# A change to a kernel

A Trainium2 kernel in raw Bass. Each change is traced through the code before it is run; then its result is given, and at the end why.

## The inputs

From the reference program:

~~~python
kernel_name = 'mk_gnn_preln_d4_gnn_r16_1abbb4'
~~~

The reference program's inputs, by name, type and shape:

~~~text
x: float32 [3125, 128]
src: int32 [100000]
dst: int32 [100000]
edge_attr_64: float32 [100000, 64]
edge_weight: float32 [100000]
L0_gnn_W: float32 [3, 128, 128]
L0_gnn_a_src: float32 [3, 128]
L0_gnn_a_dst: float32 [3, 128]
L0_gnn_b: float32 [3, 128]
L1_gnn_mW1: float32 [320, 128]
L1_gnn_mb1: float32 [128]
L1_gnn_mW2: float32 [128, 128]
L1_gnn_mb2: float32 [128]
L1_gnn_mW3: float32 [128, 128]
L1_gnn_mb3: float32 [128]
L1_gnn_uW1: float32 [256, 128]
L1_gnn_ub1: float32 [128]
L1_gnn_uW2: float32 [128, 128]
L1_gnn_ub2: float32 [128]
L1_gnn_gamma: float32 [128]
L1_gnn_beta: float32 [128]
L2_gnn_Wl0: float32 [128, 128]
L2_gnn_bl0: float32 [128]
L2_gnn_Wr0: float32 [128, 128]
L2_gnn_br0: float32 [128]
L2_gnn_att0: float32 [4, 32]
L2_gnn_bias0: float32 [128]
L2_gnn_g0: float32 [128]
L2_gnn_b0: float32 [128]
L2_gnn_Wl1: float32 [128, 128]
L2_gnn_bl1: float32 [128]
L2_gnn_Wr1: float32 [128, 128]
L2_gnn_br1: float32 [128]
L2_gnn_att1: float32 [4, 32]
L2_gnn_bias1: float32 [128]
L2_gnn_g1: float32 [128]
L2_gnn_b1: float32 [128]
L3_gnn_W1: float32 [128, 128]
L3_gnn_b1: float32 [128]
L3_gnn_g1: float32 [128]
L3_gnn_be1: float32 [128]
L3_gnn_W2: float32 [128, 128]
L3_gnn_b2: float32 [128]
L3_gnn_g2: float32 [128]
L3_gnn_be2: float32 [128]
~~~

## The kernel

This version passes the check below. Parts that the changes do not touch are left out, as marked.

~~~python
import concourse.bass as bass
from concourse import mybir
from contextlib import ExitStack, contextmanager
F32 = mybir.dt.float32
I32 = mybir.dt.int32
BF16 = mybir.dt.bfloat16
ALU = mybir.AluOpType
ACT = mybir.ActivationFunctionType
AX = mybir.AxisListType
N = 3125
E = 100000
D = 128
P = 128
BN = 128
NB = (N + BN - 1) // BN
NODES = NB * BN
REST = N - (NB - 1) * BN
CELLS = NB
TG = 4
GE = TG * P
NG = (E + NB * (GE - 1)) // GE
SLOTS = NG * GE
ET = 784
# ... lines 24 to 29 left out
SC_T = 8
RING = 8
HEADS = 4
HD = D // HEADS
EPS = 1e-5
PARTS = 3
BIG = float(2 ** 100)
OUTSIDE = -1048576.0
COLUMNS = NG * TG
COLUMN_PARTS = [min(P, COLUMNS - n) for n in range(0, COLUMNS, P)]
# ... lines 40 to 52 left out
    def sb(name, shape, dt=F32):
        return ctx.enter_context(nc.sbuf_tensor(f"{name}_{nc.next_id()}", shape, dt))
# ... lines 55 to 59 left out
    def step(ins):
        count[0] += 1
        ins.then_inc(sem, 1)
        eng.wait_ge(sem, count[0])
        return count[0]
    return step
def wait(eng, sem, value):
    if not isinstance(value, int) or value > 0:
        eng.wait_ge(sem, value)
def group_at(i, r):
    return i + r // RING, r % RING
def pipeline(nc, eng, c, depth, step):
    def blocks(g, n):
        if c is None:
            return [None] * n
        _, values = nc.values_load_multi_w_load_instructions(
            c.gblk[0:1, bass.ds(g, n)], engines=[eng.engine], min_val=0, max_val=NB - 1,
            skip_runtime_bounds_check_because="the sort counts the blocks that end before a group, NB - 1 at most")
        return values
    def plain(s, b, at):
        return [(*divmod(s + d, RING), b[s + d - at]) if 0 <= s + d < NG else None for d in range(depth)]
    b = blocks(0, depth)
    for s in range(1 - depth, 1):
        step(plain(s, b, 0))
    turns = (NG - depth) // RING
    with eng.Fori(0, turns) as i:
        b = blocks(RING * i + 1, RING + depth - 1)
        for j in range(1, RING + 1):
            step([(*group_at(i, j + d), b[j - 1 + d]) for d in range(depth)])
    last = RING * turns + 1
    b = blocks(last, NG - last)
    for s in range(last, NG):
        step(plain(s, b, last))
def sort_edges(nc, c, src, dst, w, ea, recs):
    with ExitStack() as ctx:
        sb, pb = buffers(nc, ctx)
# ... lines 96 to 98 left out
        before = sb("before", [CELLS, ET + 1, NB])
# ... lines 100 to 110 left out
        sb, pb = buffers(nc, ctx)
# ... lines 112 to 227 left out
def scatter_records(nc, c, ea, recs, vals, meta, iota32, before, base, gend):
    BATCHES = ET // SC_T
    with ExitStack() as ctx:
        sb, pb = buffers(nc, ctx)
        hot = [sb(f"hot{k}", [P, SC_T, 2, 32], BF16) for k in range(2)]
        hott = [sb(f"hott{k}", [64, SC_T * P], BF16) for k in range(2)]
# ... lines 234 to 243 left out
        prior = [sb(f"prior{k}", [P, SC_T]) for k in range(2)]
        recb = [sb(f"recb{k}", [P, SC_T, REC]) for k in range(2)]
        idxb = [sb(f"idxb{k}", [P, SC_T], I32) for k in range(2)]
# ... lines 247 to 253 left out
        with phase(nc, "consts", "hot_ready", "turned", "hott_out", "same_ready", "prior_ready", "ranked", "owned", "prior_out",
# ... lines 255 to 258 left out
            with nc.Block() as block:
                @block.sync
                def _(sp):
                    def load(i, k, last):
                        n = 2 * i + k
                        sp.wait_ge(scattered[k], i * (16 * SC_T))
                        at = bass.ds(n * SC_T, SC_T)
                        sp.dma_start(recb[k][0:112, :, 0:EF], head[0:112, at, :]).then_inc(ea_in[k], 16)
                        sp.dma_start(recb[k][112:P - 1, :, 0:EF], head[112:P - 1, at, :]).then_inc(ea_in[k], 16)
                        if last:
                            sp.dma_start(recb[k][P - 1:P, :, 0:EF], tail[:, at, :]).then_inc(ea_in[k], 16)
# ... lines 270 to 402 left out
def load_meta(nc, c, recs):
    parts = COLUMN_PARTS
    with ExitStack() as ctx:
        sb, pb = buffers(nc, ctx)
# ... lines 407 to 409 left out
        with phase(nc, "rows_in0", "rows_in1", "picked", "turned", "src_out", "dst_out", "consts") as \
                (in0, in1, picked, turned, src_out, dst_out, consts):
            rows_in = (in0, in1)
            with nc.Block() as block:
# ... lines 414 to 432 left out
                def _(act):
                    for n, rows in enumerate(parts):
# ... lines 435 to 438 left out
                        act.activation(wcols, ps[n % 2][:, 2, 0:rows], ACT.Copy).then_inc(src_out, 1)
# ... lines 440 to 464 left out
        sb, pb = buffers(nc, ctx)
# ... lines 466 to 469 left out
        at = sb("at", [P, PAIRS])
# ... lines 471 to 477 left out
        firsts = nc.dram_tensor(f"firsts_{nc.next_id()}", (NB * CELLS + 1, 1), I32, kind="Internal").ap()
# ... lines 479 to 546 left out
def spread_pairs(nc, c):
    with ExitStack() as ctx:
        sb, pb = buffers(nc, ctx)
        pick = [sb(f"pick{k}", [P, len(COLUMN_PARTS), 512]) for k in range(2)]
        mine = sb("mine", [P, len(COLUMN_PARTS)])
# ... lines 552 to 594 left out
def dense_tiles(nc, c, counts, weights):
    BATCHES = PAIRS // PB
    with ExitStack() as ctx:
        sb, pb = buffers(nc, ctx)
# ... lines 599 to 609 left out
        with phase(nc, "consts", "hots", "hot_ready", "opened", "paired", "cleared", "copied", "begun",
# ... lines 611 to 613 left out
            with nc.Block() as block:
                @block.gpsimd
                def _(g):
# ... lines 617 to 621 left out
                    g.memset(half[:, :], BIG / 2).then_inc(consts, 1)
# ... lines 623 to 625 left out
                    with g.Fori(0, NB) as b:
                        for r in range(CELLS // RUN):
                            g.wait_ge(logged[r], b + 1)
                            g.wait_ge(logs_out[r], b * 16)
                            g.sem_inc(begun, 1)
                            g.tensor_tensor(none[r][:, :, :], logs[r][:, :, :], far[r][:, :, :], ALU.subtract).then_inc(masked[r], 1)
                @block.vector
                def _(ve):
                    ve.wait_ge(consts, 6)
                    def heat(n, k):
                        ve.wait_ge(paired, (n - 1) * PB)
                        at = bass.ds(n * PB, PB)
                        for m in range(5):
                            value = c.pair[:, m, at].rearrange("p (a j) -> p a j", j=2).unsqueeze(2).to_broadcast([P, PB // 2, P, 2])
                            if m < 2:
                                ve.tensor_tensor(hot[k][:, m, :, :, :], iotan[:, :, :].unsqueeze(1).to_broadcast([P, PB // 2, P, 2]), value, ALU.is_equal).then_inc(hots, 1)
                            else:
                                if m == 2:
                                    ve.wait_ge(hots, 2 * n + 2)
                                ins = ve.tensor_tensor(hot[k][:, m, :, :, :], hot[k][:, 1, :, :, :], value, ALU.mult)
                        ins.then_inc(hot_ready, 1)
                    for n in range(2):
                        at = slice(n * PB, (n + 1) * PB)
                        for m in range(5):
                            value = c.pair[:, m, at].rearrange("p (a j) -> p a j", j=2).unsqueeze(2).to_broadcast([P, PB // 2, P, 2])
                            if m < 2:
                                ve.tensor_tensor(hot[n][:, m, :, :, :], iotan[:, :, :].unsqueeze(1).to_broadcast([P, PB // 2, P, 2]), value, ALU.is_equal).then_inc(hots, 1)
                            else:
                                if m == 2:
                                    ve.wait_ge(hots, 2 * n + 2)
# ... lines 656 to 661 left out
                def _(pe):
# ... lines 663 to 669 left out
                    with pe.Fori(0, BATCHES // 2) as i:
                        for k in range(2):
                            n = 2 * i + k
                            _, turn = nc.values_load_multi_w_load_instructions(
                                c.turn[0:1, bass.ds(n * PB, PB)], engines=[pe.engine], min_val=0, max_val=2 * SLOT - 2,
                                skip_runtime_bounds_check_because="the place of a cell among two runs")
# ... lines 676 to 679 left out
                            pe.sem_inc(begun, 1)
# ... lines 681 to 690 left out
                def _(act):
                    act.wait_ge(consts, 6)
                    act.wait_ge(opened, 1)
                    def clear(r, k, at):
                        act.activation(ps[:, k * SLOT:k * SLOT + RUN, :].rearrange("p q f -> p (q f)"),
                                       band[:, at, :, :].rearrange("p q a f -> p (q a f)"), ACT.Copy).then_inc(cleared, 1)
# ... lines 697 to 700 left out
                    def row(b, parity):
                        for r in range(CELLS // RUN):
# ... lines 703 to 708 left out
                            act.activation(both[r][:, :, :, :].rearrange("p q a f -> p (q a f)"),
                                           ps[:, k * SLOT:k * SLOT + RUN, :].rearrange("p q f -> p (q f)"), ACT.Copy).then_inc(copied, 1)
# ... lines 711 to 735 left out
def normalise(nc, c, x, out, relu=True, scale=None, shift=None, add_to=None, elu=False):
    with ExitStack() as ctx:
        sb, pb = buffers(nc, ctx)
# ... lines 739 to 745 left out
        rows = sb("ln_rows", [BN, 2, D])
        with phase(nc, "v", "rows_in", "var_ready", "std_ready", "coef_ready", "normed", "exped", "pre") as \
# ... lines 748 to 751 left out
            with nc.Block() as block:
                @block.sync
                def _(sp):
                    if not plain:
                        sp.dma_start(rows[:, 0, :], scale.partition_broadcast(BN)).then_inc(rows_in, 16)
                        sp.dma_start(rows[:, 1, :], shift.partition_broadcast(BN)).then_inc(rows_in, 16)
# ... lines 758 to 770 left out
                def _(ve):
# ... lines 772 to 784 left out
                    if not plain:
                        ve.wait_ge(rows_in, 32)
# ... lines 787 to 802 left out
def linear(nc, c, terms, width, out, addend=None, func=None, table=None, table_cols=None, row_scale=None):
    with ExitStack() as ctx:
        sb, pb = buffers(nc, ctx)
# ... lines 806 to 809 left out
        with phase(nc, "turned", "turned_out", "summed", "added", "applied", "stored") as \
                (turned, turned_out, summed, added, applied, stored):
            with nc.Block() as block:
# ... lines 813 to 842 left out
                def _(ve):
                    for b in range(NB):
# ... lines 845 to 847 left out
                        elif row_scale is not None:
                            ins = ve.tensor_scalar(out[:, b, 0:width], po[b % 2][:, 0:width], row_scale(b), None, ALU.mult)
# ... lines 850 to 852 left out
                @block.sync
                def _(sp):
                    if table is not None:
                        sp.wait_ge(added, NB)
# ... lines 857 to 867 stand in the diff
                                 in_offset=bass.IndirectOffsetOnAxis(ap=idxb[r][:, k:k + 1], axis=0)) \
                .then_inc(rows_in[r], 16)
    for r in range(RING):
        gather(0, r)
    with g.Fori(1, NG // RING) as i:
        for r in range(RING):
            gather(i, r)
    for r in range(NG % RING):
        gather(NG // RING, r)
def next_idx(act, c, idxb, idx_ready, rows_in, i, r):
    act.wait_ge(rows_in[r], (i + 1) * (16 * TG))
    act.activation(idxb[r][:, :], c.idx[:, bass.ds(RING * i + r + RING, 1), :], ACT.Copy).then_inc(idx_ready, 1)
def first_idx(act, c, idxb, idx_ready):
    for r in range(RING):
        act.activation(idxb[r][:, :], c.idx[:, r, :], ACT.Copy).then_inc(idx_ready, 1)
# ... lines 883 to 887 left out
def one_hot(ve, c, out, g, weight=None):
# ... lines 889 to 897 left out
def gat_pass(nc, c, counts):
# ... lines 899 to 904 left out
    with ExitStack() as ctx:
        sb, pb = buffers(nc, ctx)
# ... lines 907 to 914 left out
        ps_acc = [pb(f"ps_acc{k}", [P, 512]) for k in range(2)]
        width = lambda g: min(TURN, NB - g * TURN)
        with phase(nc, "logs_in0", "logs_in1", "told", "srow_a", "srow_v", "d8_ready", "bent_ready", "y_ready", "top_ready", "low_ready",
# ... lines 918 to 927 left out
            with nc.Block() as block:
                @block.sync
                def _(sp):
                    for b in range(NB):
                        wait(sp, top_ready, b - 1)
                        sp.dma_start(logs[b % 2][:, :], counts[b * P:(b + 1) * P, :]).then_inc(logs_in[b % 2], 16)
                @block.tensor
                def _(pe):
# ... lines 936 to 944 left out
                    def add_up(n):
                        b, g = divmod(n, GROUPS)
                        wait_out(pe, n)
                        if g == 0:
                            wait(pe, acc_done, b - 1)
# ... lines 950 to 973 left out
                def _(act):
                    for g in range(0, GROUPS, 2):
                        act.wait_ge(told, g + 1)
                        act.activation(srow[:, g * TURN * P:(g * TURN + width(g)) * P],
                                       ps_t[g % 4][:, 0:width(g), :].rearrange("p t f -> p (t f)"), ACT.Copy).then_inc(srow_a, 1)
# ... lines 979 to 985 left out
                    def weigh(b):
                        act.wait_ge(low_ready, b + 1)
                        act.activation(y[b % SPAN][:, :], y[b % SPAN][:, :], ACT.Exp, bias=low[b % 2][:, 0:1],
                                       accum_out=c.acc[:, b, D:D + 1]).then_inc(exped, 1)
# ... lines 990 to 992 left out
                    for b in range(NB):
                        for g in range(0, GROUPS, 2):
                            move(act, b * GROUPS + g, lambda to, of: act.activation(to, of, ACT.Copy)).then_inc(out_a, 1)
# ... lines 996 to 1000 left out
                def _(ve):
                    ve.tensor_scalar(d8[:, :], c.rows[:, :, D + 1], 1 - SLOPE, None, ALU.mult).then_inc(d8_ready, 1)
# ... lines 1003 to 1012 left out
                    def score(b):
# ... lines 1014 to 1020 left out
                        ve.tensor_scalar(low[b % 2][:, :], top[b % 2][:, :], -1.0, None, ALU.mult).then_inc(low_ready, 1)
                    def keep(b):
                        ve.wait_ge(summed, (b + 1) * GROUPS)
                        ve.tensor_copy(c.acc[:, b, 0:D], ps_acc[b % 2][:, 0:D]).then_inc(acc_done, 1)
# ... lines 1025 to 1040 left out
        sb, pb = buffers(nc, ctx)
# ... lines 1042 to 1070 left out
        sb, pb = buffers(nc, ctx)
# ... lines 1072 to 1118 left out
def load_rows(nc, pairs):
    with phase(nc, "loaded") as (loaded,):
        with nc.Block() as block:
            @block.sync
            def _(sp):
                for dst, src in pairs:
                    sp.dma_start(dst, src).then_inc(loaded, 16)
                sp.wait_ge(loaded, 16 * len(pairs))
MA = D + 2
def mlp_pass(nc, c, table, recs, w1, b1, w2, b2, hots, hotts):
    with ExitStack() as ctx:
        sb, pb = buffers(nc, ctx)
        rows = [sb(f"rows{r}", [P, TG, D]) for r in range(RING)]
        feat = [sb(f"feat{r}", [P, TG, EF]) for r in range(RING)]
        idxb = [sb(f"idxb{r}", [P, TG], I32) for r in range(RING)]
        hot = [sb(f"hot{r}", [P, TG, BN]) for r in range(RING)]
        dist = sb("dist", [BN, GE])
        hott = [sb(f"hott{k}", [BN, GE], BF16) for k in range(4)]
# ... lines 1137 to 1148 left out
        ps_acc = [pb(f"ps_acc{k}", [BN, 512]) for k in range(2)]
        rv = recs.rearrange("(g k p) f -> p g k f", p=P, k=TG)
        with phase(nc, "idx_ready", "in0", "in1", "in2", "in3", "in4", "in5", "in6", "in7", "feat0", "feat1", "feat2", "feat3", "feat4", "feat5", "feat6", "feat7", "w_in", "ones_set",
                   "hot_ready", "tgt_ready", "dist_ready", "hott_ready", "featt_ready", "featt_out",
                   "sum1", "gelu1", "sum2", "biased", "wcol", "gelu2", "agg_done", "acc_done", "begun",
                   "hst0", "hst1", "hst2", "hst3", "hst4", "hst5", "hst6", "hst7", "tst0", "tst1", "tst2", "tst3") as \
                (idx_ready, in0, in1, in2, in3, in4, in5, in6, in7, feat0, feat1, feat2, feat3, feat4, feat5, feat6, feat7, w_in, ones_set,
                 hot_ready, tgt_ready, dist_ready, hott_ready, featt_ready, featt_out,
                 sum1, gelu1, sum2, biased, wcol, gelu2, agg_done, acc_done, begun,
                 hst0, hst1, hst2, hst3, hst4, hst5, hst6, hst7, tst0, tst1, tst2, tst3):
            hot_stored, hott_stored = (hst0, hst1, hst2, hst3, hst4, hst5, hst6, hst7), (tst0, tst1, tst2, tst3)
            rows_in, feat_in = (in0, in1, in2, in3, in4, in5, in6, in7), (feat0, feat1, feat2, feat3, feat4, feat5, feat6, feat7)
# ... lines 1161 to 1167 stand in the diff
                    sp.dma_start(w2s[:, :], w2).then_inc(w_in, 16)
                    with nc.allow_non_contiguous_dma("one column"):
                        sp.dma_start(b1c[:, :], b1.rearrange("(f a) -> f a", a=1)).then_inc(w_in, 16)
                    sp.dma_start(b2r[:, 0, :], b2.partition_broadcast(P)).then_inc(w_in, 16)
                    def load(i, r):
                        wait(sp, featt_ready, RING * i + r - RING + 1)
                        sp.dma_start(feat[r][:, :, :], rv[:, bass.ds(RING * i + r, 1), :, 0:EF] if not isinstance(i, int)
                                     else rv[:, RING * i + r, :, 0:EF]).then_inc(feat_in[r], 16)
                    def store(i, r):
                        n = RING * i + r
                        at = bass.ds(n, 1)
                        sp.wait_ge(hot_ready, n + 1)
                        sp.sem_inc(begun, 1)
                        sp.dma_start(hots[:, at, :].rearrange("p o f -> p (o f)"), hot[r][:, :, :].rearrange("p q n -> p (q n)")) \
                            .then_inc(hot_stored[r], 16)
                        sp.wait_ge(hott_ready, n + 1)
                        sp.sem_inc(begun, 1)
                        sp.dma_start(hotts[:, at, :].rearrange("p o f -> p (o f)"), hott[r % 4][:, :]).then_inc(hott_stored[r % 4], 16)
# ... lines 1186 to 1202 left out
                def _(pe):
                    pe.wait_ge(w_in, 64)
                    pe.wait_ge(ones_set, 2)
                    def step(stages):
                        last, mid, first = stages
                        if last:
                            i, r, _ = last
                            g, k = RING * i + r, r % 2
                            pe.wait_ge(gelu1, g + 1)
                            wait(pe, biased, g - 1)
                            for q in range(TG):
                                ins = pe.matmul(ps_2[k][:, q, :], g1[k][:, q * P:(q + 1) * P], w2s[:, :],
                                                start=True, stop=True)
                            ins.then_inc(sum2, 1)
                        if mid:
                            i, r, b = mid
                            mg, mk = RING * i + r, r % 2
                            pe.wait_ge(hott_ready, mg + 1)
                            wait(pe, gelu1, mg - 1)
                            for m in range(PARTS):
                                pe.matmul(ps_1[mk][:, :], c.mine[:, bass.ds(b, 1), m, :].rearrange("p a f -> p (a f)"),
                                          hott[r % 4][:, :], start=m == 0, stop=False)
                            pe.wait_ge(featt_out, mg + 1)
                            pe.matmul(ps_1[mk][:, :], w1c[:, :], featt[mk][:, :], start=False, stop=False)
                            pe.wait_ge(rows_in[r], (i + 1) * (16 * TG))
                            for q in range(TG):
                                ins = pe.matmul(ps_1[mk][:, q * P:(q + 1) * P], rows[r][:, q, :], c.ident[:, :],
                                                is_transpose=True, start=False, stop=q == TG - 1)
                            ins.then_inc(sum1, 1)
                        if first:
                            i, r, _ = first
                            fg = RING * i + r
                            wait(pe, dist_ready, fg)
                            spread_targets(pe, c, ps_tgt, fg).then_inc(tgt_ready, 1)
                            pe.wait_ge(feat_in[r], (i + 1) * 16)
                            wait(pe, featt_out, fg)
                            pe.sem_inc(begun, 1)
                            for q in range(TG):
                                ins = pe.transpose(ps_featt[0:EF, q * P:(q + 1) * P], feat[r][:, q, :], c.ident[:, :])
                            ins.then_inc(featt_ready, 1)
                        if last:
                            i, r, _ = last
                            pe.wait_ge(gelu2, g + 1)
                            pe.wait_ge(wcol, g + 1)
                            wait(pe, acc_done, g - 1)
                            for q in range(TG):
                                ins = pe.matmul(ps_acc[k][:, 0:MA], hot[r][:, q, :], g2[k][:, q, :],
                                                start=q == 0, stop=q == TG - 1)
                            ins.then_inc(agg_done, 1)
                    pipeline(nc, pe, c, 3, step)
                @block.vector
                def _(ve):
# ... lines 1255 to 1257 left out
                    def step(stages):
                        last, _, first = stages
                        if last:
                            i, r, b = last
                            g, k = RING * i + r, r % 2
                            wait(ve, agg_done, g - 1)
                            ve.tensor_scalar(g2[k][:, :, D + 1], c.wgt[:, bass.ds(g, 1), :], 1.0, None, ALU.mult) \
                                .then_inc(wcol, 1)
                            ve.wait_ge(sum2, g + 1)
                            wait(ve, gelu2, g)
                            ve.tensor_tensor(u2[:, :, :], ps_2[k][:, :, :], b2r[:, :, :].to_broadcast([P, TG, D]), ALU.add) \
                                .then_inc(biased, 1)
                        if first:
                            i, r, _ = first
                            fg, fk = RING * i + r, r % 2
                            wait(ve, hot_stored[r], 16 * i)
                            one_hot(ve, c, hot[r], fg).then_inc(hot_ready, 1)
                            ve.wait_ge(featt_ready, fg + 1)
                            wait(ve, sum1, fg - 1)
                            ve.tensor_copy(featt[fk][:, :], ps_featt[0:EF, :]).then_inc(featt_out, 1)
                        if last:
                            ve.wait_ge(agg_done, g + 1)
                            wait(ve, acc_done, g)
                            ve.tensor_tensor(c.acc[:, bass.ds(b, 1), 0:MA], c.acc[:, bass.ds(b, 1), 0:MA],
                                             ps_acc[k][:, 0:MA].unsqueeze(1), ALU.add).then_inc(acc_done, 1)
                    pipeline(nc, ve, c, 3, step)
                @block.scalar
                def _(act):
                    act.wait_ge(w_in, 64)
                    first_idx(act, c, idxb, idx_ready)
                    def step(stages):
                        last, mid, first = stages
                        if last:
                            i, r, _ = last
                            g, k = RING * i + r, r % 2
# ... lines 1293 to 1305 stand in the diff
                            act.wait_ge(tgt_ready, g + 1)
                            wait(act, hott_ready, g)
                            act.activation(dist[:, :], ps_tgt[0:BN, :], ACT.Abs, bias=c.minus_p[0:BN, :]).then_inc(dist_ready, 1)
                            act.wait_ge(dist_ready, g + 1)
                            wait(act, sum1, g - 3)
                            wait(act, hott_stored[r % 4], 16 * (2 * i + r // 4))
                            act.activation(hott[r % 4][:, :], dist[:, :], ACT.Relu, bias=c.ones[0:BN, 0:1], scale=-1.0) \
                                .then_inc(hott_ready, 1)
                    pipeline(nc, act, None, 3, step)
HW = HD + 1
TW = HEADS * HW + HEADS
DIG = 16
DIGITS = ((0, 5, 3, 4), (4, 3, 3, 4), (8, 0, 7, 8))
def mask_tables(nc, c):
    SC = TG * HEADS
    CUT = SC + HEADS
    with ExitStack() as ctx:
        sb, pb = buffers(nc, ctx)
# ... lines 1324 to 1330 left out
        with phase(nc, "v", "consts", "sel_set", "blk_ready", "told", "even") as (v, consts, sel_set, blk_ready, told, even):
            with nc.Block() as block:
# ... lines 1333 to 1355 left out
                def _(ve):
                    step = chained(ve, v)
                    ve.tensor_copy(blk[:, :], c.gblk[:, :]).then_inc(blk_ready, 1)
                    step(ve.tensor_copy(low[:, :, :], c.dlo[:, :, :]))
                    ve.wait_ge(consts, 1)
                    for k, (at, shift, cap, values) in enumerate(DIGITS):
                        step(ve.tensor_scalar(digit_i[k][:, :, :], low[:, :, :], shift, cap, ALU.arith_shift_right, ALU.bitwise_and))
                        step(ve.tensor_copy(digit_f[k][:, :, :], digit_i[k][:, :, :]))
                        step(ve.tensor_tensor(c.digits[:, :, :, at:at + values].rearrange("p g q j -> p (g q) j"),
                                              iota8[:, 0:values].unsqueeze(1).to_broadcast([P, NG * TG, values]),
                                              digit_f[k][:, :, :].rearrange("p g q -> p (g q)").unsqueeze(2).to_broadcast([P, NG * TG, values]),
                                              ALU.is_equal))
                    ve.wait_ge(told, 1)
# ... lines 1369 to 1380 stand in the diff
        SC = TG * HEADS
        CUT = SC + HEADS
        rows = [sb(f"rows{r}", [P, TG, TW]) for r in range(RING)]
        idxb = [sb(f"idxb{r}", [P, TG], I32) for r in range(RING)]
        hot = [sb(f"hot{r}", [P, TG, BN]) for r in range(RING)]
        hott = [sb(f"hott{r}", [BN, GE], BF16) for r in range(RING)]
        sc = [sb(f"sc{r}", [P, CUT]) for r in range(RING)]
        bent = [sb(f"bent{k}", [D, GE]) for k in range(2)]
        parts = [sb(f"parts{k}", [P, P], BF16) for k in range(2)]
        res = sb("res", [P, CUT])
        srow = sb("srow", [P, P], BF16)
        gtop = sb("gtop", [BN, HEADS])
        there = sb("there", [P, SC])
        t = [sb(f"t{k}", [P, CUT]) for k in range(4)]
# ... lines 1395 to 1400 stand in the diff
        ps_e = pb("ps_e", [D, 512])
        ps_sc = pb("ps_sc", [P, 512])
        ps_srow = pb("ps_srow", [P, 1024], BF16)
        ps_top = [pb(f"ps_top{k}", [BN, 512]) for k in range(TOPS)]
        ps_node = pb("ps_node", [P, 512])
        ps_acc = pb("ps_acc", [BN, 512])
        with phase(nc, "idx_ready", "in0", "in1", "in2", "in3", "in4", "in5", "in6", "in7",
# ... lines 1408 to 1442 stand in the diff
                    ve.wait_ge(att_set, 1)
# ... lines 1444 to 1457 stand in the diff
                            wait(ve, agg_done, g - 1)
                            ve.tensor_tensor(val[k][:, :, :, :],
                                             rows[r][:, :, 0:HEADS * HW].rearrange("p q (f h) -> p q f h", h=HEADS),
# ... lines 1461 to 1468 stand in the diff
                            wi, wr, _ = weights
                            wg = RING * wi + wr
                            ve.wait_ge(at_edges, wg + 1)
                            ve.tensor_reduce(there[:, :].rearrange("p (q h) -> p q h", q=TG),
                                             ps_node[:, 0:PARTS * SC].rearrange("p (q m h) -> p q h m", q=TG, m=PARTS),
                                             AX.X, ALU.add).then_inc(summed, 1)
                            ve.wait_ge(summed, wg + 1)
                            ve.tensor_tensor(t[wr % 4][:, 0:SC], sc[wr][:, 0:SC], there[:, :], ALU.subtract).then_inc(t_ready, 1)
                        if score:
# ... lines 1478 to 1480 left out
                            ve.tensor_tensor(sc[sr][:, 0:SC].rearrange("p (q h) -> p q h", q=TG),
                                             ps_sc[:, 0:SC].rearrange("p (q h) -> p q h", q=TG),
                                             rows[sr][:, :, HEADS * HW:TW], ALU.add).then_inc(sc_out, 1)
                        if maxima:
# ... lines 1485 to 1487 left out
                            reset = c.reset[:, bass.ds(mg, 1)]
# ... lines 1489 to 1495 left out
                        if score or merge:
# ... lines 1497 to 1499 left out
                            hi, mid, lo = (parts[ck][:, m * CUT:(m + 1) * CUT] for m in range(PARTS))
                            ve.wait_ge(hi_out, n + 1)
                            wait(ve, lo_out, n)
                            ve.tensor_tensor(res[:, :], sc[cr][:, :], hi, ALU.subtract).then_inc(res_ready, 1)
                        if maxima:
                            top(1)
                        if score or merge:
                            ve.wait_ge(mid_out, n + 1)
                            ve.tensor_tensor(lo, res[:, :], mid, ALU.subtract).then_inc(lo_out, 1)
                        if maxima:
                            top(2)
# ... lines 1511 to 1519 stand in the diff
                            ve.scalar_tensor_tensor(new, last, reset, gtop[:, :], ALU.add, ALU.max).then_inc(newtop, 1)
# ... lines 1521 to 1527 stand in the diff
                    first_idx(act, c, idxb, idx_ready)
                    def step(stages):
                        sums, weights, merge, maxima, score, edges = stages
                        if maxima:
                            mg = RING * maxima[0] + maxima[1]
                            act.wait_ge(srow_ready, mg + 1)
                            wait(act, tops, HEADS * mg)
                            act.activation(srow[:, :], ps_srow[:, 0:P], ACT.Copy).then_inc(srow_out, 1)
                        if score or merge:
                            cr = score[1] if score else (merge[1] + 2) % RING
                            n = RING * score[0] + score[1] if score else RING * merge[0] + merge[1] + 2
                            ck = cr % 2
                            wait(act, srow_ready, n - 1)
                            wait(act, at_edges, n - 3)
                            hi, mid = (parts[ck][:, m * CUT:(m + 1) * CUT] for m in range(2))
                            if score:
                                act.activation(parts[ck][:, 64:P], c.digits[:, bass.ds(n, 1), :, :].rearrange("p a q j -> p (a q j)"),
                                               ACT.Copy).then_inc(dig_out, 1)
                                act.wait_ge(sc_out, n + 1)
                            if merge:
                                act.wait_ge(newtop, RING * merge[0] + merge[1] + 1)
                            act.activation(hi, sc[cr][:, :], ACT.Copy).then_inc(hi_out, 1)
                        if weights:
                            i, r, _ = weights
                            g, k = RING * i + r, r % 2
                            act.wait_ge(t_ready, g + 1)
                            act.wait_ge(drop_ready, g + 1)
                            wait(act, val_ready, g - 1)
                            wait(act, faded_ok, g - 1)
                            act.activation(p[k][:, :], t[r % 4][:, :], ACT.Exp).then_inc(p_ready, 1)
                        if score or merge:
                            act.wait_ge(res_ready, n + 1)
                            act.activation(mid, res[:, :], ACT.Copy).then_inc(mid_out, 1)
                        if edges:
                            ei, er, _ = edges
                            eg = RING * ei + er
# ... lines 1564 to 1572 stand in the diff
                    def step(stages):
                        sums, weights, _, maxima, score, edges = stages
                        if maxima:
                            mi, mr, _ = maxima
# ... lines 1577 to 1580 left out
                            pe.transpose(ps_srow[:, 0:P], parts[mr % 2][:, :], c.identb[:, :]).then_inc(srow_ready, 1)
                        if weights:
# ... lines 1583 to 1586 left out
                            maxima_parts = parts[r % 2][0:BN, 0:PARTS * CUT].rearrange("p (m j) -> p m j", m=PARTS)[:, :, SC:CUT]
# ... lines 1588 to 1611 left out
                        if sums:
                            i, r, _ = sums
                            g, k = RING * i + r, r % 2
                            pe.wait_ge(val_ready, g + 1)
                            wait(pe, acc_done, g)
                            for q in range(TG):
                                ins = pe.matmul(ps_acc[:, 0:HEADS * HW], hot[r][:, q, :],
                                                val[k][:, q, :, :].rearrange("p f h -> p (f h)"),
                                                start=q == 0, stop=q == TG - 1)
                            ins.then_inc(agg_done, 1)
# ... lines 1622 to 1641 stand in the diff
        sb, pb = buffers(nc, ctx)
        wt = [sb(f"wt{k}", [P, NB, P]) for k in range(RINGS)]
        ps_acc = [pb(f"ps_acc{k}", [P, 512]) for k in range(2)]
        with phase(nc, "w_in0", "w_in1", "w_in2", "agg_done", "acc_done") as (w_in0, w_in1, w_in2, agg_done, acc_done):
            w_in = (w_in0, w_in1, w_in2)
            with nc.Block() as block:
                @block.sync
                def _(sp):
                    for b in range(NB):
                        wait(sp, agg_done, b - RINGS + 1)
# ... lines 1652 to 1654 left out
                def _(pe):
                    for b in range(NB):
                        pe.wait_ge(w_in[b % RINGS], (b // RINGS + 1) * 16)
                        wait(pe, acc_done, b - 1)
# ... lines 1659 to 1661 left out
                        ins.then_inc(agg_done, 1)
                @block.vector
                def _(ve):
                    for b in range(NB):
                        ve.wait_ge(agg_done, b + 1)
                        ve.tensor_copy(c.acc[:, b, 0:D], ps_acc[b % 2][:, 0:D]).then_inc(acc_done, 1)
def cut_rows(ve, step, c, rows):
    hi, mid, lo = (c.mine[:, :, m, :] for m in range(PARTS))
    step(ve.tensor_copy(hi, rows))
    step(ve.tensor_tensor(c.other[:, :, :], rows, hi, ALU.subtract))
    step(ve.tensor_copy(mid, c.other[:, :, :]))
    step(ve.tensor_tensor(lo, c.other[:, :, :], mid, ALU.subtract))
# ... lines 1674 to 1679 left out
def gnn_kernel(nc, a, out):
    c = Chip()
    dram = lambda name, rows, cols: nc.dram_tensor(name, (rows, cols), F32, kind="Internal").ap()
    recs = dram("records", SLOTS + ET, REC)
    counts = dram("log_counts", NODES, NODES)
# ... lines 1685 to 1690 stand in the diff
    rest = lambda ap: ap[N - REST:N, :]
    full = [BN, NB, D]
    with ExitStack() as ctx:
        sb, pb = buffers(nc, ctx)
# ... lines 1695 to 1698 left out
        c.gblk = sb("gblk", [1, NG], I32)
# ... lines 1700 to 1723 left out
        c.acc = sb("acc", [BN, NB, GW])
# ... lines 1725 to 1736 left out
        with ExitStack() as layer:
# ... lines 1738 to 1740 left out
            rows2 = lb("rows2", [BN, NB, 2 * D])
# ... lines 1742 to 1752 left out
            def before(ve, step):
# ... lines 1754 to 1775 left out
        with ExitStack() as layer:
# ... lines 1777 to 1779 left out
            attr = lb("attr", [BN, 1, D])
# ... lines 1781 to 1788 left out
            for l in ("0", "1"):
                with ExitStack() as prep:
                    rows2 = buffers(nc, prep)[0]("rows2", [BN, NB, D + TW])
# ... lines 1792 to 1796 left out
                    def turn(ve, step):
                        for to, of in ((w[:, 0:D], 0), (w[:, D:2 * D], 1), (brow[:, 0, :], 2), (brow[:, 1, :], 3), (attr[:, 0, :], 4)):
                            ve.tensor_copy(to.rearrange("p (f h) -> p h f", h=HEADS), raw[:, of, :].rearrange("p (h f) -> p h f", h=HEADS))
                        step(ve.memset(rows2[:, :, 2 * D:2 * D + HEADS], 1.0))
                    vector_steps(nc, turn)
                    linear(nc, c, [(c.h, w[:, :])], 2 * D, rows2, addend=lambda b: brow[:, :, :].rearrange("p a f -> p (a f)"))
                    def before(ve, step):
                        linear_part = rows2[:, :, 2 * D + HEADS:D + TW]
                        step(ve.tensor_tensor(c.other[:, :, :], rows2[:, :, D:2 * D], attr[:, :, :].to_broadcast(full), ALU.mult))
                        step(ve.tensor_reduce(den[:, :, :], c.other[:, :, :].rearrange("p b (f h) -> p b h f", h=HEADS), AX.X, ALU.add))
                        step(ve.tensor_scalar(linear_part, den[:, :, :], 0.2, None, ALU.mult))
                        step(ve.memset(linear_part[64:P, NB - 1, :], -BIG))
# ... lines 1809 to 1816 stand in the diff
                    for h in range(HEADS):
                        step(ve.tensor_tensor(c.other[:, :, h * HD:(h + 1) * HD],
                                              c.acc[:, :, 0:D].rearrange("p b (f h) -> p b h f", h=HEADS)[:, :, h, :],
                                              den[:, :, h:h + 1].to_broadcast([BN, NB, HD]), ALU.mult))
# ... lines 1821 to 1880 left out
~~~

## The check

Each version is built for the chip and then run in the instruction-level simulator with its race detector on. The run must end, and the outputs must be finite and agree with the reference within bounds. A version can fail by a data race, a semaphore race, a deadlock, NaN or inf, wrong values, a read of memory that it has not written, or a refusal by the build. The simulator fills memory that was never written with NaN and refuses most reads of bytes that still belong to an earlier tile.

## Change 1, to the kernel above

~~~diff
--- before.py
+++ after.py
@@ -857,11 +857,11 @@
                         sp.dma_start(table.rearrange("(b p) f -> p b f", p=BN), out[:, :, 0:table_cols]) \
                             .then_inc(stored, 16)
                         sp.wait_ge(stored, 16)
-def gather_rows(g, table, rows, idxb, idx_ready, rows_in, agg_done, begun):
+def gather_rows(g, table, rows, idxb, idx_ready, rows_in, rows_used, begun):
     def gather(i, r):
         n = RING * i + r
         g.wait_ge(idx_ready, n + 1)
-        wait(g, agg_done, n - RING + 1)
+        wait(g, rows_used, n - RING + 1)
         g.sem_inc(begun, 1)
         for k in range(TG):
             g.indirect_dma_start(out=rows[r][:, k, :], out_offset=None, in_=table,
@@ -1161,7 +1161,7 @@
             with nc.Block() as block:
                 @block.gpsimd
                 def _(g):
-                    gather_rows(g, table, rows, idxb, idx_ready, rows_in, agg_done, begun)
+                    gather_rows(g, table, rows, idxb, idx_ready, rows_in, sum1, begun)
                 @block.sync
                 def _(sp):
                     sp.dma_start(w1c[:, :], w1[2 * D:2 * D + EF, :]).then_inc(w_in, 16)
@@ -1293,13 +1293,13 @@
                             act.wait_ge(biased, g + 1)
                             wait(act, agg_done, g - 1)
                             act.activation(g2[k][:, :, 0:D], u2[:, :, :], ACT.Gelu_apprx_tanh).then_inc(gelu2, 1)
-                            next_idx(act, c, idxb, idx_ready, rows_in, i, r)
                         if mid:
                             g, k = RING * mid[0] + mid[1], mid[1] % 2
                             act.wait_ge(sum1, g + 1)
                             wait(act, sum2, g - 1)
                             act.activation(g1[k][:, :], ps_1[k][:, :], ACT.Gelu_apprx_tanh, bias=b1c[:, 0:1]) \
                                 .then_inc(gelu1, 1)
+                            next_idx(act, c, idxb, idx_ready, rows_in, mid[0], mid[1])
                         if first:
                             i, r, _ = first
                             g = RING * i + r
@@ -1369,12 +1369,12 @@
                     step(ve.tensor_copy(apart[:, :], ps[:, 0:NG]))
                     step(ve.tensor_tensor(c.reset[:, 1:NG], apart[:, 1:NG], apart[:, 0:NG - 1], ALU.not_equal))
                     step(ve.memset(c.reset[:, 0:1], 1.0))
-                    step(ve.tensor_scalar(c.reset[:, :], c.reset[:, :], -BIG, None, ALU.mult))
+                    step(ve.tensor_scalar(c.reset[:, :], c.reset[:, :], -16 * BIG, None, ALU.mult))
                 @block.tensor
                 def _(pe):
                     pe.wait_ge(blk_ready, 1)
                     pe.matmul(ps[:, 0:NG], c.ones[0:1, :], blk[:, :], start=True, stop=True).then_inc(told, 1)
-def gatv2_pass(nc, c, table, att, hots, hotts):
+def gatv2_pass(nc, c, table, att, hots, hotts, targets):
     TOPS = 3
     with ExitStack() as ctx:
         sb, pb = buffers(nc, ctx)
@@ -1395,6 +1395,8 @@
         p = [sb(f"p{k}", [P, CUT]) for k in range(2)]
         val = [sb(f"val{k}", [P, TG, HW, HEADS]) for k in range(2)]
         faded = sb("faded", [BN, HW, HEADS])
+        acc = [sb(f"acc{k}", [BN, HEADS * HW]) for k in range(2)]
+        mine = [sb(f"mine{r}", [BN, PARTS, D], BF16) for r in range(RING)]
         picked = sb("picked", [D, D])
         att1 = sb("att1", [D, HEADS])
         att4 = sb("att4", [D, HEADS])
@@ -1408,35 +1410,45 @@
                    "hin0", "hin1", "hin2", "hin3", "hin4", "hin5", "hin6", "hin7", "att_set", "att_cols", "cut_set",
                    "sum_e", "bent_ready", "sc_ready", "sc_out", "dig_out", "hi_out", "res_ready", "mid_out", "lo_out", "srow_ready", "srow_out",
                    "tops", "topped", "newtop", "drop_ready", "at_edges", "summed", "t_ready", "p_ready", "val_ready", "agg_done",
-                   "faded_ok", "acc_done", "begun") as \
+                   "faded_ok", "acc_done", "kept", "begun") as \
                 (idx_ready, in0, in1, in2, in3, in4, in5, in6, in7,
                  hin0, hin1, hin2, hin3, hin4, hin5, hin6, hin7, att_set, att_cols, cut_set,
                  sum_e, bent_ready, sc_ready, sc_out, dig_out, hi_out, res_ready, mid_out, lo_out, srow_ready, srow_out,
                  tops, topped, newtop, drop_ready, at_edges, summed, t_ready, p_ready, val_ready, agg_done,
-                 faded_ok, acc_done, begun):
+                 faded_ok, acc_done, kept, begun):
             rows_in = (in0, in1, in2, in3, in4, in5, in6, in7)
             hots_in = (hin0, hin1, hin2, hin3, hin4, hin5, hin6, hin7)
             with nc.Block() as block:
                 @block.gpsimd
                 def _(g):
-                    gather_rows(g, table, rows, idxb, idx_ready, rows_in, agg_done, begun)
+                    gather_rows(g, table, rows, idxb, idx_ready, rows_in, val_ready, begun)
                 @block.sync
                 def _(sp):
-                    def load(i, r):
+                    def blocks(g, n):
+                        _, values = nc.values_load_multi_w_load_instructions(
+                            c.gblk[0:1, bass.ds(g, n)], engines=[sp.engine], min_val=0, max_val=NB - 1,
+                            skip_runtime_bounds_check_because="the sort counts the blocks that end before a group, NB - 1 at most")
+                        return values
+                    def load(i, r, b):
                         n = RING * i + r
                         at = bass.ds(n, 1)
                         wait(sp, agg_done, n - RING + 1)
                         sp.sem_inc(begun, 1)
                         sp.dma_start(hott[r][:, :], hotts[:, at, :].rearrange("p o f -> p (o f)")).then_inc(hots_in[r], 16)
+                        sp.dma_start(mine[r][:, :, :].rearrange("p m f -> p (m f)"),
+                                     targets[:, bass.ds(b, 1), :].rearrange("p o f -> p (o f)")).then_inc(hots_in[r], 16)
                         sp.dma_start(hot[r][:, :, :].rearrange("p q n -> p (q n)"), hots[:, at, :].rearrange("p o f -> p (o f)")) \
                             .then_inc(hots_in[r], 16)
+                    b = blocks(0, RING)
                     for r in range(RING):
-                        load(0, r)
+                        load(0, r, b[r])
                     with sp.Fori(1, NG // RING) as i:
+                        b = blocks(RING * i, RING)
                         for r in range(RING):
-                            load(i, r)
+                            load(i, r, b[r])
+                    b = blocks(NG - NG % RING, NG % RING)
                     for r in range(NG % RING):
-                        load(NG // RING, r)
+                        load(NG // RING, r, b[r])
                 @block.vector
                 def _(ve):
                     ve.tensor_tensor(picked[:, :], c.ident[:, :], att, ALU.mult).then_inc(att_set, 1)
@@ -1444,14 +1456,14 @@
                     ve.tensor_reduce(att1[:, :], picked[:, :].rearrange("p (f h) -> p h f", h=HEADS), AX.X, ALU.add).then_inc(att_set, 1)
                     ve.wait_ge(att_set, 2)
                     ve.tensor_scalar(att4[:, :], att1[:, :], 0.8, None, ALU.mult).then_inc(att_cols, 1)
-                    for buf in (*sc, *parts):
+                    for buf in (*sc, *parts, *acc):
                         ins = ve.memset(buf[:, :], 0.0)
                     ins.then_inc(cut_set, 1)
                     ve.wait_ge(cut_set, 1)
                     def step(stages):
                         sums, weights, merge, maxima, score, _ = stages
                         if sums:
-                            i, r, b = sums
+                            i, r, _ = sums
                             g, k = RING * i + r, r % 2
                             ve.wait_ge(rows_in[r], (i + 1) * (16 * TG))
                             ve.wait_ge(p_ready, g + 1)
@@ -1461,8 +1473,7 @@
                                              p[k][:, 0:SC].rearrange("p (q h) -> p q h", q=TG).unsqueeze(2)
                                              .to_broadcast([P, TG, HW, HEADS]), ALU.mult).then_inc(val_ready, 1)
                             wait(ve, acc_done, g)
-                            ve.tensor_tensor(faded[:, :, :], c.acc[:, bass.ds(b, 1), 0:HEADS * HW]
-                                             .rearrange("p a (f h) -> p (a f) h", h=HEADS),
+                            ve.tensor_tensor(faded[:, :, :], acc[(r - 1) % 2][:, :].rearrange("p (f h) -> p f h", h=HEADS),
                                              p[k][:, SC:CUT].unsqueeze(1).to_broadcast([BN, HW, HEADS]), ALU.mult) \
                                 .then_inc(faded_ok, 1)
                         if weights:
@@ -1511,9 +1522,9 @@
                         if sums:
                             ve.wait_ge(agg_done, g + 1)
                             ve.wait_ge(faded_ok, g + 1)
-                            ve.tensor_tensor(c.acc[:, bass.ds(b, 1), 0:HEADS * HW],
-                                             faded[:, :, :].rearrange("p f h -> p (f h)").unsqueeze(1),
-                                             ps_acc[:, 0:HEADS * HW].unsqueeze(1), ALU.add).then_inc(acc_done, 1)
+                            wait(ve, kept, g - 1)
+                            ve.tensor_tensor(acc[r % 2][:, :], faded[:, :, :].rearrange("p f h -> p (f h)"),
+                                             ps_acc[:, 0:HEADS * HW], ALU.add).then_inc(acc_done, 1)
                         if maxima:
                             top(3)
                             ve.wait_ge(topped, HEADS * mg + HEADS)
@@ -1521,7 +1532,7 @@
                             ve.wait_ge(newtop, mg + 1)
                             wait(ve, p_ready, mg - 3)
                             ve.scalar_tensor_tensor(t[mr % 4][:, SC:CUT], last, reset, new, ALU.add, ALU.subtract).then_inc(drop_ready, 1)
-                    pipeline(nc, ve, c, 6, step)
+                    pipeline(nc, ve, None, 6, step)
                 @block.scalar
                 def _(act):
                     act.wait_ge(cut_set, 1)
@@ -1564,9 +1575,12 @@
                             act.wait_ge(sum_e, eg + 1)
                             wait(act, sc_ready, eg - 1)
                             act.activation(bent[er % 2][:, :], ps_e[:, :], ACT.Relu).then_inc(bent_ready, 1)
+                            next_idx(act, c, idxb, idx_ready, rows_in, ei, er)
                         if sums:
-                            next_idx(act, c, idxb, idx_ready, rows_in, sums[0], sums[1])
-                    pipeline(nc, act, None, 6, step)
+                            i, r, b = sums
+                            act.wait_ge(acc_done, RING * i + r + 1)
+                            act.activation(c.acc[:, bass.ds(b, 1), 0:HEADS * HW], acc[r % 2][:, :].unsqueeze(1), ACT.Copy).then_inc(kept, 1)
+                    pipeline(nc, act, c, 6, step)
                 @block.tensor
                 def _(pe):
                     pe.wait_ge(att_cols, 1)
@@ -1622,20 +1636,19 @@
                         if maxima:
                             spread_scores((3,))
                         if edges:
-                            i, r, b = edges
+                            i, r, _ = edges
                             eg = RING * i + r
-                            pe.wait_ge(hots_in[r], (i + 1) * 32)
+                            pe.wait_ge(hots_in[r], (i + 1) * 48)
                             wait(pe, bent_ready, eg)
                             for m in range(PARTS):
-                                pe.matmul(ps_e[:, :], c.mine[:, bass.ds(b, 1), m, :].rearrange("p a f -> p (a f)"),
-                                          hott[r][:, :], start=m == 0, stop=False)
+                                pe.matmul(ps_e[:, :], mine[r][:, m, :], hott[r][:, :], start=m == 0, stop=False)
                             pe.wait_ge(rows_in[r], (i + 1) * (16 * TG))
                             for q in range(TG):
                                 ins = pe.matmul(ps_e[:, q * P:(q + 1) * P],
                                                 rows[r][:, q, 0:D],
                                                 c.ident[:, :], is_transpose=True, start=False, stop=q == TG - 1)
                             ins.then_inc(sum_e, 1)
-                    pipeline(nc, pe, c, 6, step)
+                    pipeline(nc, pe, None, 6, step)
 def gcn_pass(nc, c, weights):
     RINGS = 3
     with ExitStack() as ctx:
@@ -1685,6 +1698,7 @@
     weights = dram("edge_weights", NODES, NODES)
     src_tab = dram("source_table", NODES, D)
     head_tab = dram("head_table", NODES, TW)
+    targets = nc.dram_tensor("targets", (BN, NB, PARTS * D), BF16, kind="Internal").ap()
     hots = nc.dram_tensor("one_hots", (P, NG, GE), F32, kind="Internal").ap()
     hotts = nc.dram_tensor("one_hots_t", (BN, NG, GE), BF16, kind="Internal").ap()
     whole = lambda ap: ap[0:N - REST, :].rearrange("(b p) f -> p b f", p=BN)
@@ -1809,8 +1823,9 @@
                         cut_rows(ve, step, c, rows2[:, :, 0:D])
                         step(ve.memset(c.acc[:, :, :], 0.0))
                     vector_steps(nc, before)
-                    load_rows(nc, [(head_tab.rearrange("(b p) f -> p b f", p=BN), rows2[:, :, D:D + TW])])
-                gatv2_pass(nc, c, head_tab, attr[:, 0, :], hots, hotts)
+                    load_rows(nc, [(head_tab.rearrange("(b p) f -> p b f", p=BN), rows2[:, :, D:D + TW]),
+                                   (targets, c.mine[:, :, :, :].rearrange("p b m f -> p b (m f)"))])
+                gatv2_pass(nc, c, head_tab, attr[:, 0, :], hots, hotts, targets)
                 def divide(ve, step):
                     step(ve.tensor_scalar(den[:, :, :], c.acc[:, :, D:HEADS * HW], 1e-16, None, ALU.add))
                     step(ve.reciprocal(den[:, :, :], den[:, :, :]))
~~~

### Trace

1. Hunks in order.
- `gather_rows`: the ring wait on `rows[r]` becomes the parameter `rows_used`.
- `mlp_pass` Pool: passes `sum1`.
- `mlp_pass` ACT: `next_idx` moves from `last` to `mid`; touches `idxb`, `idx_ready`, `c.idx`.
- `mask_tables`: `c.reset` scaled by `-16 * BIG`.
- `gatv2_pass`: new `acc[0..1]`, `mine[0..7]`, semaphore `kept`; Pool passes `val_ready`.
- SP: loads `c.gblk` into registers; a third DMA fills `mine[r]` from `targets` on `hots_in[r]`.
- DVE: memset of `acc`; `faded` reads `acc[(r-1)%2]`; the sum goes to `acc[r%2]` after `kept`; pipeline without `c`.
- ACT: `next_idx` moves from `sums` to `edges`; `sums` copies `acc` to `c.acc[b]`; pipeline with `c`.
- PE: waits 48 per load, reads `mine[r]`, pipeline without `c`.
- Kernel: DRAM `targets`, stored from `c.mine` by `load_rows`.

2. Constants. NB = 25, GE = 512, NG = (100000 + 25·511)//512 = 112775//512 = 220; 220 = 27·8 + 4. In `plain`, step s gives stage d the group s + d.

3. Index range of the moved `next_idx`. It reads `c.idx` at g + 8. In the old place (`last`, `sums`, d = 0) the steps s = 0..219 cover g = 0..219. In `mlp_pass`, `mid` (d = 1) over s = -2..219 is live for g = 0..219; in `gatv2_pass`, `edges` (d = 5) over s = -5..219 is live for the same groups. The largest index stays 227, and `idx_ready` still ends at 8 + 220.

4. Can `next_idx` overwrite `idxb[r]` while a gather reads it? It begins `act.wait_ge(rows_in[r], (i + 1) * (16 * TG))`. For g = 0 that is 64, all four gathers of group 0. Gather 8 into slot 0 needs `idx_ready` ≥ 9, which only this copy gives, so no later DMA fills the count. For g = 219 (i = 27, r = 3): 28·64 = 1792, and slot 3 gets 28 gathers. That wait closes it.

5. `mlp_pass`, gather n waits `sum1` ≥ n − 7. The printed readers of `rows[r]` are the four transposing matmuls in `mid`, the last carrying `.then_inc(sum1, 1)`. The Trainium skill, TensorE: Matmul & The Clock Gate, states that matmuls start and end in program order, so that increment covers all four. Gather 8 waits `sum1` ≥ 1, group 0 consumed. No cycle: ACT's `next_idx` for g waits only on gather g, which needs `sum1` of g − 8.

6. `gatv2_pass`, gather n waits `val_ready` ≥ n − 7. `rows` of group g is read by PE in `edges`, DVE in `score`, DVE in `sums`. `val(g)` waits `p_ready` ≥ g + 1; `p(g)` waits `t_ready`; `t(g)` reads `sc`, and ACT's `hi` waits `sc_out`; `bent` waits `sum_e`. The score read precedes `val` by four steps on DVE and lies on the chain through `at_edges`. The waits tying `sc_ready` to `bent_ready` and `at_edges` to `lo_out` are in lines left out. For liveness, step s `edges` needs gather s + 5, which needs `val` of group s − 3, issued three steps earlier.

7. SP load. `hots_in[r]` now gains 48 per load; PE waits (i+1)·48, and slot 3 ends at 28·48. Load n + 8 waits `agg_done` ≥ n + 1, which follows PE's wait for load n, so two loads never share the count in flight. `mine[r]` is read in `edges` of group n, before the `sums` matmul that raises `agg_done` on the same engine. Register loads: `blocks(0, 8)`, `blocks(8i, 8)` for i = 1..26 up to group 215, `blocks(216, 4)` up to 219, inside `c.gblk` of length 220. `targets` is bf16 [128, 25, 384], `mine` bf16 [128, 3, 128]: no cast on the SP queue. `load_rows` waits 32 for both stores, after `cut_rows` in `vector_steps`. Whether other waits on `hots_in` exist in lines left out cannot be seen; PE's later use of `hot[r]` follows the 48 wait.

8. The `acc` ring, HW = 33, width 132.
- g = 0: `faded` reads `acc[(0-1)%2]` = `acc[1]`, zeroed by the memsets; DVE waits `cut_set` ≥ 1 on the last memset, now `acc[1]` itself. The sum writes `acc[0]`, `kept` wait −1 skipped.
- g = 1: `faded` reads `acc[0]` after `wait(ve, acc_done, 1)`; writes `acc[1]`.
- g = 2: writes `acc[0]` after `kept` ≥ 1, ACT's copy of group 0. `faded(1)` also read `acc[0]`; `ve.wait_ge(faded_ok, 3)` covers it.
- g = 219: reads `acc[0]`, writes `acc[1]` after `kept` ≥ 218, the copy of group 217. Parity of r equals parity of g since RING is even.
ACT reads `acc[r%2]` after `acc_done` ≥ g + 1. DVE's `kept` wait at step s needs ACT to finish step s − 2, so no cycle forms. The add has one PSUM input, legal for VectorE.

9. Values at a block change. Before, `faded` read a zeroed `c.acc[b]`; now it reads the previous block's sum times exp(last + reset − new). With reset = −2^104 and scores no lower than about −2^100, the exponent is near −2^104, finite in fp32, and Exp gives 0. With the old −2^100 it could cancel against a `-BIG` maximum; the new factor removes that. `newtop` = max(last + reset, gtop) stays finite. Inside a block, the last group's copy holds the full sum, provided it lands last.

10. The new ACT write to `c.acc`. Before the change DVE wrote `c.acc[b]`, and each write was chained: the add waits `faded_ok` ≥ g + 1, and `faded` waits `acc_done` ≥ g. Is copy g ordered after copy g − 1 when both name one block? On average 100000/25 = 4000 edges per block is about 8 groups, so groups 0 and 1 likely share b = 0 and write the same 132 columns. Copy 1 waits `acc_done` ≥ 2. DVE's add for group 1 waits `kept` ≥ 0, met at once; in general add g waits `kept` ≥ g − 1, which covers copy g − 2 only. ACT's waits between the two copies (among them `srow_ready`, `sc_out`, `newtop`, `t_ready`, `res_ready`, `sum_e`, `rows_in`) come from PE, DVE and DMA work, whose own waits on `kept` reach copy g − 2 at most. No wait names `kept` ≥ g on ACT. The two writes are joined by queue order alone. The Trainium skill, VectorE: DVE Perf Modes, records that a read-after-write between consecutive instructions on one engine is not made safe by issue order under relaxed ordering, with the same seen for ScalarE; it gives no completion order for two ScalarE writes. The kernel's own `wait(act, hott_ready, g)` and `wait(ve, lo_out, n)` guard such same-engine reuse; the new copy has no such line. This is an unordered write-after-write on `c.acc[:, 0, 0:132]`.

11. Remaining. ACT now loads `c.gblk` with 13 values per turn and writes through a register offset in fp32 SBUF, as DVE did; space grows by 8·768 + 2·528 = 7200 bytes per partition, and the total cannot be formed. The register address may affect how the detector sees the overlap.

12. Weighing. Ring waits, counts and values close on printed lines. The one open item is step 10: copies of groups 0 and 1 into the same block with no semaphore path, present on every schedule from the first `gatv2_pass`. The forecast is a data race there; a pass remains likely if same-engine writes several instructions apart count as ordered.

Verdict before the run: it fails with a data race (chance of passing: 42 in 100).

### Result

The version failed with a data race.

~~~text
RaceCondition: Single-core race (core 0)
WRITE(acc_4448) without proper synchronization with prior op WRITE(acc_4448) which is Activation instruction #4440, but this WRITE is only synchronized with Activation instructions through #4439.
Prior Instruction I-21368 : ACT Activation out=[dt.float32@acc_4448_set:R[Activation_tmp_21366][[3400, 128], [1, 132]]] in=[dt.float32@acc1_18981_set:[[132, 128], [1, 132]], 0, 1, 0] func=ActivationFunctionType.Copy  update:S[kept_19044]++1
Current Instruction I-21381 : ACT Activation out=[dt.float32@acc_4448_set:R[Activation_tmp_21379][[3400, 128], [1, 132]]] in=[dt.float32@acc0_18980_set:[[132, 128], [1, 132]], 0, 1, 0] func=ActivationFunctionType.Copy  update:S[kept_19044]++1
~~~

## Trying a fix

Step 10 found this fault. The WRITE(acc_4448) of I-21381, reading acc0, is synchronized only through Activation #4439, while I-21368, reading acc1, is #4440. Both are `kept` copies. ACT needs `kept` ≥ g before copy g; another wait on DVE would leave the queue order on ACT unchanged.

~~~diff
--- before.py
+++ after.py
@@ -1580,4 +1580,5 @@
                             i, r, b = sums
                             act.wait_ge(acc_done, RING * i + r + 1)
+                            wait(act, kept, RING * i + r)
                             act.activation(c.acc[:, bass.ds(b, 1), 0:HEADS * HW], acc[r % 2][:, :].unsqueeze(1), ACT.Copy).then_inc(kept, 1)
                     pipeline(nc, act, c, 6, step)
~~~

Copy g - 1 raises `kept` to g, so copy g starts only after every earlier copy has landed. Copy 0 skips the wait, and copy 219 asks for 219, already issued on the same queue, so no deadlock arises. No space is added. The remaining risk is a hidden second fault in the moved ring waits, which rest partly on left-out lines. Chance of passing: 86 in 100.

The patched version passed the check.

The run confirms that the missing order between the `kept` copies was the only fault the check found; the patched version was not run on a chip. The patch cures it. Copies up to 217 were already ordered for the check by an indirect path, so the wait adds order only before copies 218 and 219. "another wait on DVE would leave the queue order on ACT unchanged" is no bar: `kept` ≥ g before add g would also order copy g, through `acc_done`. The moved ring waits were not tested alone.

## Why change 1 failed

The rule comes from the message: a write is ordered only with ScalarE instructions up to the last one it is synchronized with. While `score or merge` is live, VectorE's add follows `ve.wait_ge(mid_out, n + 1)`, and that `mid` stands after the previous copy on ScalarE. `merge` (group s + 2) ends at pipeline step 217. In pipeline step 218 the latest ScalarE instruction seen is `mid` of pipeline step 217, directly before copy 217, so the pair is likely copies 217 and 218. The message fits this: its prior write reads `acc1`, the buffer of an odd group, and its current write reads `acc0`. Copy 219 has the same gap after copy 218.

Before the change VectorE wrote `c.acc`, chained by `wait(ve, acc_done, g)` and `faded_ok`.

Chip harm is unsettled: the Trainium skill, PSUM — Partial Sum Buffer, calls ScalarE's queue strict FIFO, which gives the order of issue and leaves open how two writes land.

The trace in hindsight. Step 10 decided it with the right line and the missing `kept` ≥ g wait, but the wrong pair. The last sentence of step 10 is false for groups 0 and 1, and step 12 is false in "copies of groups 0 and 1 into the same block with no semaphore path": in pipeline step 1 ScalarE's `mid` follows copy 0, VectorE waits on `mid_out` before the add, and copy 1 waits on `acc_done` ≥ 2. Step 10's "queue order alone" holds only at pipeline steps 218 and 219. The result settles step 11's doubt: the register offset hid nothing. Step 6 rested on left-out waits, unchanged in the patched version, so step 12's "close on printed lines" claimed more than they showed.

To carry over. When a write to a shared destination moves to another engine in a staged pipeline, check that a semaphore path orders each write after the previous one, directly or through another engine. Rerun that check on the closing steps, where drained stages remove waits that ordered the pair indirectly.
